# A change to a kernel

A Trainium2 kernel in raw Bass. Each change is traced through the code before it is run; then its result is given, and at the end why.

## The inputs

From the reference program:

~~~python
kernel_name = 'mk_macaron_d1_jaxref_r8_7181f5'
~~~

The reference program's inputs, by name, type and shape:

~~~text
L0_attn_x: float32 [8, 512, 128]
L0_attn_W_q: float32 [128, 128]
L0_attn_W_k: float32 [128, 128]
L0_attn_W_v: float32 [128, 128]
L0_attn_W_o: float32 [128, 128]
L0_ffn_ln1_g: float32 [128]
L0_ffn_ln1_b: float32 [128]
L0_ffn_Wqkv: float32 [128, 384]
L0_ffn_bqkv: float32 [384]
L0_ffn_Wo: float32 [128, 128]
L0_ffn_bo: float32 [128]
L0_ffn_ln2_g: float32 [128]
L0_ffn_ln2_b: float32 [128]
L0_ffn_gate_w: float32 [128, 8]
L0_ffn_W1: float32 [8, 128, 512]
L0_ffn_b1: float32 [8, 512]
L0_ffn_W2: float32 [8, 512, 128]
L0_ffn_b2: float32 [8, 128]
L0_ffn_rW1: float32 [128, 512]
L0_ffn_rb1: float32 [512]
L0_ffn_rW2: float32 [512, 128]
L0_ffn_rb2: float32 [128]
L0_ffn_coef_w: float32 [128, 2]
L0_ffn_coef_b: float32 [2]
~~~

## The kernel

This version passes the check below. Parts that the changes do not touch are left out, as marked.

~~~python
from contextlib import ExitStack
import concourse.bass as bass
# ... lines 3 to 8 stand in the diff
P = 128
BATCH, SEQ, D = 8, 512, 128
HEADS, DH = 16, 8
TOKENS = BATCH * SEQ
TILES = TOKENS // P
TPB = SEQ // P
EXPERTS, FFN = 8, 512
FC = FFN // P
PARTS = 3
EPS = 1e-5
SCALE = float(DH) ** -0.5
Q_SLOTS = [(0, 3), (0, 2), (0, 1)]
K_SLOTS = [0, 0, 0, 1, 1, 2]
SLOT_ROWS = DH * len(K_SLOTS)
# ... lines 23 to 28 stand in the diff
    return ap.unsqueeze(2).to_broadcast([ap.shape[0], ap.shape[1], n])
class Core:
    def __init__(self, nc, ctx, args):
        def sb(name, shape, dt=F32):
            return ctx.enter_context(nc.sbuf_tensor(name, shape, dt))
        self.nc, self.a = nc, args
        self.x_tok = sb("x_tok", [P, TILES, D])
        self.y_tok = sb("y_tok", [P, TILES, D])
        self.x_feat = sb("x_feat", [P, TOKENS])
        self.q_stack = [sb(f"q_stack{i}", [P, HEADS, SEQ], BF16) for i in range(2)]
        self.k_stack = [sb(f"k_stack{i}", [P, HEADS, SEQ], BF16) for i in range(2)]
        self.ident = sb("ident", [P, P])
        self.ones_row = sb("ones_row", [1, P])
        self.w_qkv = sb("w_qkv", [P, 3 * D])
        self.b_qk = sb("b_qk", [P, 2])
        self.b_v = sb("b_v", [1, D])
        self.w_o = sb("w_o", [P, D])
        self.b_o = sb("b_o", [1, D])
# ... lines 47 to 56 stand in the diff
        self.q_dram = dram("q_dram", [BATCH, HEADS, PARTS, DH, SEQ], BF16)
        self.k_dram = dram("k_dram", [BATCH, HEADS, PARTS, DH, SEQ], BF16)
# ... lines 59 to 64 stand in the diff
    def end_layer(self):
        self.nc.clear_and_free_semaphores(self.sems)
        self.nc.all_engine_barrier()
        self.sems = []
def setup(k):
    nc, a = k.nc, k.a
    with ExitStack() as ctx:
# ... lines 72 to 77 stand in the diff
            (k.w_qkv[:], a["w_qkv"]), (k.b_qk[:], a["b_qk"]),
            (k.b_v[:], a["b_v"]), (k.w_o[:], a["w_o"]), (k.b_o[:], a["b_o"]),
# ... lines 80 to 94 stand in the diff
            pool.wait_ge(filled, 1)
            pool.affine_select(out=k.ident[:], in_=k.ident[:], compare_op=ALU.not_equal, fill=1.0,
                               base=0, pattern=[[-1, P]], channel_multiplier=1).then_inc(filled, 1)
            pool.wait_ge(filled, 2)
# ... lines 99 to 114 stand in the diff
    TC = TILES // C
    with ExitStack() as ctx:
        def sb(n, shape):
            return ctx.enter_context(nc.sbuf_tensor(f"{name}_{n}", shape, F32))
        total, var, sd, r, t = (sb(n, [P, TILES]) for n in ("total", "var", "sd", "r", "t"))
        square = sb("square", [P, 2, TC, D])
        done, centered, squared, summed, rooted = (
            k.sem(f"{name}_{n}")
            for n in ("done", "centered", "squared", "summed", "rooted"))
        block = ctx.enter_context(nc.Block())
        @block.scalar
        def _(act):
            for c in range(C):
                act.wait_ge(centered, c + 1)
                if c >= 2:
                    act.wait_ge(summed, c - 1)
                act.activation(square[:, c % 2], dst[:, c * TC:(c + 1) * TC, :],
                               ACT.Square).then_inc(squared, 1)
            act.wait_ge(summed, C + 1)
            act.activation(sd[:], var[:], ACT.Sqrt).then_inc(rooted, 1)
        @block.vector
        def _(dve):
            n = 0
            for c in range(C):
                dve.tensor_reduce(total[:, c * TC:(c + 1) * TC], src[:, c * TC:(c + 1) * TC, :],
                                  AX.X, ALU.add).then_inc(done, 1)
            n += C
            dve.wait_ge(done, n)
            dve.tensor_scalar(total[:], total[:], -1.0 / D, None, ALU.mult).then_inc(done, 1)
            n += 1
            dve.wait_ge(done, n)
            for c in range(C):
                s = slice(c * TC, (c + 1) * TC)
                dve.tensor_tensor(dst[:, s, :], src[:, s, :], bcast_free(total[:, s], D),
                                  ALU.add).then_inc(centered, 1)
            for c in range(C):
                dve.wait_ge(squared, c + 1)
                dve.tensor_reduce(var[:, c * TC:(c + 1) * TC], square[:, c % 2], AX.X,
                                  ALU.add).then_inc(summed, 1)
            dve.wait_ge(summed, C)
            dve.tensor_scalar(var[:], var[:], 1.0 / D, EPS, ALU.mult, ALU.add).then_inc(summed, 1)
            dve.wait_ge(summed, C + 1)
            dve.wait_ge(rooted, 1)
            dve.reciprocal(r[:], sd[:]).then_inc(done, 1)
            for out, x0, x1 in ((t, r, r), (t, t, var)):
                n += 1
                dve.wait_ge(done, n)
                dve.tensor_tensor(out[:], x0[:], x1[:], ALU.mult).then_inc(done, 1)
            n += 1
            dve.wait_ge(done, n)
            dve.tensor_scalar(t[:], t[:], -0.5, 1.5, ALU.mult, ALU.add).then_inc(done, 1)
            n += 1
            dve.wait_ge(done, n)
            dve.tensor_tensor(r[:], r[:], t[:], ALU.mult).then_inc(done, 1)
# ... lines 169 to 171 left out
            for c in range(C):
                s = slice(c * TC, (c + 1) * TC)
                dve.tensor_tensor(dst[:, s, :], dst[:, s, :], bcast_free(r[:, s], D),
                                  ALU.mult).then_inc(done, 1)
            dve.wait_ge(done, n + C)
def to_features(k, src, gain, bias, name):
    nc = k.nc
    with ExitStack() as ctx:
        ps = ctx.enter_context(nc.psum_tensor(f"{name}_ps", [P, BATCH, SEQ], F32))
        turned = k.sem(f"{name}_turned")
        moved = k.sem(f"{name}_moved")
        block = ctx.enter_context(nc.Block())
        @block.tensor
        def _(pe):
            for t in range(TILES):
                last = pe.transpose(ps[:, t // TPB, (t % TPB) * P:(t % TPB + 1) * P], src[:, t, :],
                                    k.ident[:])
                if t % TPB == TPB - 1:
                    last.then_inc(turned, 1)
        @block.scalar
        def _(act):
            for b in range(0, BATCH, 2):
                act.wait_ge(turned, b + 1)
                act.activation(k.x_feat[:, b * SEQ:(b + 1) * SEQ], ps[:, b], ACT.Identity,
                               scale=gain, bias=bias).then_inc(moved, 1)
        @block.vector
        def _(dve):
            for b in range(1, BATCH, 2):
                dve.wait_ge(turned, b + 1)
                dve.tensor_scalar(k.x_feat[:, b * SEQ:(b + 1) * SEQ], ps[:, b], gain, bias,
                                  ALU.mult, ALU.add).then_inc(moved, 1)
            dve.wait_ge(moved, BATCH)
def project(k, rope, name):
    nc = k.nc
    RING = 3
    with ExitStack() as ctx:
        def sb(n, shape, dt=F32):
            return ctx.enter_context(nc.sbuf_tensor(f"{name}_{n}", shape, dt))
        def sem(n):
            return k.sem(f"{name}_{n}")
        ps = ctx.enter_context(nc.psum_tensor(f"{name}_ps", [P, RING, 2, SEQ], F32))
# ... lines 213 to 217 left out
        projected, taken, whole, first, less1, second, third = map(sem, (
# ... lines 219 to 221 left out
        if rope:
            table = sb("table", [P, 2, SEQ])
            turn = sb("turn", [P, 2, 2, SEQ])
            t_loaded, rotated = map(sem, ("t_loaded", "rotated"))
        block = ctx.enter_context(nc.Block())
        items = [(b, s) for b in range(BATCH) for s in range(2)]
        @block.sync
        def _(sp):
            if rope:
                sp.dma_start(table[:], k.a["rope"].rearrange("s p t -> p s t")).then_inc(t_loaded, 16)
                sp.wait_ge(t_loaded, 16)
            for n, (b, s) in enumerate(items):
                sp.wait_ge(third, n + 1)
                for i in range(PARTS):
                    sp.dma_start((k.q_dram, k.k_dram)[s][b, :, i],
                                 part[:, n % 2, i, :]).then_inc(stored[n % 2], 16)
                if s == 1:
                    sp.wait_ge(v_moved, b + 1)
                    sp.dma_start(k.v_dram[b], v_out[:, b % 2].rearrange("p t h w -> p (t h w)")
                                 ).then_inc(v_stored[b % 2], 16)
            for i in range(2):
                sp.wait_ge(stored[i], 16 * PARTS * BATCH)
                sp.wait_ge(v_stored[i], 16 * BATCH // 2)
        @block.tensor
        def _(pe):
            for n, (b, s) in enumerate(items):
# ... lines 248 to 257 left out
                if s == 0:
                    if b >= 2:
                        pe.wait_ge(v_moved, b - 1)
                    for t in range(TPB):
                        out = ps_v[:, b % 2, t * P:(t + 1) * P]
                        xt = x[:, t * P:(t + 1) * P]
                        if rope:
                            last = pe.matmul(out, xt, k.a_w[:, 4, :], start=True, stop=True)
# ... lines 266 to 318 left out
        def _(pool):
            for n in range(len(items)):
                if rope:
                    pool.wait_ge(rotated, n + 1)
                    pool.wait_ge(taken, n + 1)
                    if n >= 2:
                        pool.wait_ge(less1, n - 1)
                    pool.tensor_tensor(full[:, n % 2], turn[:, n % 2, 0], turn[:, n % 2, 1],
                                       ALU.add).then_inc(whole, 1)
                pool.wait_ge(second, n + 1)
                pool.tensor_tensor(part[:, n % 2, 2, :], rest[:, n % 2], part[:, n % 2, 1, :],
                                   ALU.subtract).then_inc(third, 1)
def attend(k, name):
# ... lines 332 to 336 left out
    RING = 3
    TURN = (HM + TPB, MAXES + 1)
    LOADS = len(Q_SLOTS) + len(K_SLOTS)
    with ExitStack() as ctx:
        def sb(n, shape, dt=F32):
            return ctx.enter_context(nc.sbuf_tensor(f"{name}_{n}", shape, dt))
        def pb(n, shape):
            return ctx.enter_context(nc.psum_tensor(f"{name}_{n}", shape, F32))
        def sem(n):
            return k.sem(f"{name}_{n}")
# ... lines 347 to 359 left out
        loaded = [sem("loaded0"), sem("loaded1")]
# ... lines 361 to 368 left out
        block = ctx.enter_context(nc.Block())
# ... lines 370 to 446 left out
        def _(pe):
# ... lines 448 to 471 left out
            def score_keys(r, par, w):
                b2 = r - 1
# ... lines 474 to 481 left out
                for i in range(2):
                    kt = 2 * half + i
                    last = pe.matmul(ps_k[:, w % 2, i], k.k_stack[1 - par][:, head, kt * P:(kt + 1) * P],
                                     k.q_stack[1 - par][:, head, :], start=True, stop=True)
                last.then_inc(k_scored, 1)
            def apply_v(r, par, v, i):
                b2 = r - 1
# ... lines 489 to 496 left out
                for g in range(4):
                    last = pe.matmul(
# ... lines 499 to 503 left out
            def one(r, par, pass1, pass2):
# ... lines 505 to 523 left out
        def _(dve):
            dve.memset(ps_o[:], 0.0).then_inc(o_zeroed, 1)
            def invert(count):
                dve.wait_ge(d_loaded, 16 * GROUPS * count)
                dve.reciprocal(den[:], den[:]).then_inc(d_inverted, 1)
            def one(r, par, pass1, pass2):
                for n in range(MAXES):
                    if pass1:
                        dve.wait_ge(q_scored, MAXES * r + n + 1)
                        dve.tensor_reduce(maxes[:, n:n + 1], ps_q[:, (n + (n >= TURN[0])) % RING], AX.X,
                                          ALU.max).then_inc(q_maxed, 1)
                    if guard_first(r) and n == 12:
                        invert(r - 1)
            rounds(dve, one)
            invert(BATCH)
        @block.scalar
        def _(act):
            def move_o(r, j):
                b2 = r - 1
                act.wait_ge(pv_done, 8 * b2 + 2 * j + 2)
                if j == 0 and guard_first(r):
                    act.wait_ge(o_divided, b2)
                act.copy(o_sb[:, j, :], ps_o[:]).then_inc(o_moved, 1)
            def move_max(r, half, later):
# ... lines 548 to 550 left out
                act.mul(m_row[:], ps_q[0:HM, TURN[half] % RING, 0:P], -1.0).then_inc(m_first, 1)
# ... lines 552 to 556 left out
            def one(r, par, pass1, pass2):
                for h in range(HEADS):
                    if pass2:
                        b2 = r - 1
                        for w in (2 * h, 2 * h + 1):
                            act.wait_ge(k_scored, UNITS * b2 + w + 1)
                            if w % 4 == 0 and (w >= 8 or guard_first(r)):
                                act.wait_ge(pv_done, 8 * b2 + w // 4 - 1)
# ... lines 565 to 576 left out
        def _(pool):
            def split(r, half):
                idx = 2 * r + half
                pool.wait_ge(m_moved, idx + 1)
                pool.tensor_tensor(m_rest[:], m_row[:], m_part[:, half, 0, :],
                                   ALU.subtract).then_inc(m_less, 1)
                pool.tensor_tensor(m_part[:, half, 1, :], m_row[:], m_part[:, half, 0, :],
                                   ALU.subtract).then_inc(m_second, 1)
                pool.wait_ge(m_less, idx + 1)
                pool.wait_ge(m_second, idx + 1)
                pool.tensor_tensor(m_part[:, half, 2, :], m_rest[:], m_part[:, half, 1, :],
                                   ALU.subtract).then_inc(m_split, 1)
            def divide(count):
                pool.wait_ge(n_loaded, 16 * GROUPS * count)
                pool.wait_ge(d_spread, 16 * count)
                pool.tensor_tensor(k.x_feat[:, bass.ds((count - 1) * SEQ, SEQ)], o_num[:], o_den[:],
                                   ALU.mult).then_inc(o_divided, 1)
            def one(r, par, pass1, pass2):
                if guard_first(r):
                    divide(r - 1)
                if pass1:
                    split(r, 0)
                    split(r, 1)
            rounds(pool, one)
            divide(BATCH)
            pool.wait_ge(o_divided, BATCH)
def output(k, w, bias, dst, name):
    nc = k.nc
    with ExitStack() as ctx:
        ps = ctx.enter_context(nc.psum_tensor(f"{name}_ps", [P, BATCH, SEQ], F32))
        multiplied = k.sem(f"{name}_multiplied")
        added = k.sem(f"{name}_added")
        block = ctx.enter_context(nc.Block())
        @block.tensor
        def _(pe):
            for t in range(TILES):
                out = ps[:, t // TPB, (t % TPB) * P:(t % TPB + 1) * P]
                last = pe.matmul(out, k.x_feat[:, t * P:(t + 1) * P], w, start=True, stop=bias is None)
                if bias is not None:
                    last = pe.matmul(out, k.ones_row[:], bias, start=False, stop=True)
                if t % TPB == TPB - 1:
                    last.then_inc(multiplied, 1)
        @block.vector
        def _(dve):
            for b in range(BATCH):
                d = dst[:, b * TPB:(b + 1) * TPB, :].rearrange("p t d -> p (t d)")
# ... lines 623 to 679 stand in the diff
            def link(ins):
                nonlocal n
                n += 1
# ... lines 683 to 802 stand in the diff
        stored = k.sem("stored")
        block = ctx.enter_context(nc.Block())
        @block.sync
        def _(sp):
            sp.dma_start(out.rearrange("b (t p) d -> p (b t) d", p=P), k.x_tok[:]).then_inc(stored, 16)
            sp.wait_ge(stored, 16)
def ffn_layer(k, name):
    layernorm(k, k.x_tok, k.y_tok, f"{name}_outer")
    with k.nc.sbuf_tensor(f"{name}_z", [P, TILES, D], F32) as z:
        layernorm(k, k.y_tok, z, f"{name}_ln1")
        to_features(k, z, k.ln[:, 0:1], k.ln[:, 1:2], f"{name}_t1")
    project(k, False, f"{name}_proj")
    attend(k, f"{name}_att")
    output(k, k.w_o[:], k.b_o[:], k.y_tok, f"{name}_out")
# ... lines 817 to 824 stand in the diff
        layernorm(k, k.x_tok, z, f"{name}_ln")
        to_features(k, z, 1.0, 0.0, f"{name}_t")
    project(k, True, f"{name}_proj")
    attend(k, f"{name}_att")
    output(k, k.a_w[:, 5, :], None, k.x_tok, f"{name}_out")
    k.end_layer()
# ... lines 831 to 838 left out
def rope_tables():
# ... lines 840 to 843 left out
    angles = (pos * freqs.astype(np.float32)).astype(np.float32)
    sin = np.sin(angles).astype(np.float32).T
    cos = np.cos(angles).astype(np.float32).T
    both = np.zeros((2, HEADS, DH // 2, 2, SEQ), np.float32)
    both[0, :, :, 0] = cos
    both[0, :, :, 1] = cos
# ... lines 850 to 855 stand in the diff
    from concourse.bass_utils import run_bass_kernel_spmd
# ... lines 857 to 862 stand in the diff
        "a_w": np.stack([wq.T, swapped(wq).T, wk.T, swapped(wk).T, g["attn_W_v"].T, g["attn_W_o"].T]),
        "rope": rope_tables(),
        "ln": np.stack([g["ffn_ln1_g"], g["ffn_ln1_b"], g["ffn_ln2_g"], g["ffn_ln2_b"]], 1),
# ... lines 866 to 875 stand in the diff
    for name, a in arrays.items():
        feeds[f"in_{name}"] = np.ascontiguousarray(a)
        args[name] = nc.dram_tensor(f"in_{name}", a.shape, F32, kind="ExternalInput").ap()
    out = nc.dram_tensor("out", (BATCH, SEQ, D), F32, kind="ExternalOutput").ap()
    macaron(nc, args, out)
    r = run_bass_kernel_spmd(nc, [feeds], core_ids=[0])
    return r.results[0]["out"]
~~~

## The check

Each version is built for the chip and then run in the instruction-level simulator with its race detector on. The run must end, and the outputs must be finite and agree with the reference within bounds. A version can fail by a data race, a semaphore race, a deadlock, NaN or inf, wrong values, a read of memory that it has not written, or a refusal by the build. The simulator fills memory that was never written with NaN and refuses most reads of bytes that still belong to an earlier tile. The race detector takes semaphore waits and drains, with what follows from them, as order. Queue order serves between TensorE's matmuls and transposes, except in the row-tile case below; on another engine it does not order a compute instruction's write after an earlier compute instruction's read, whatever the distance. It also counts as data races, when nothing orders them, two engines on one PSUM bank and 32-partition quadrant, reads included; two matmuls from different row tiles of one tiling mode into one bank and quadrant; and two Pool instructions in which different Q7 cores both read or both write the same 16 partitions, the cores being counted from each operand's start partition. A wait on an engine's compute instruction covers its earlier compute instructions. Most reads of SBUF or PSUM bytes last written under another tensor's name are refused, padding included.

## Change 1, to the kernel above

~~~diff
--- before.py
+++ after.py
@@ -3,6 +3,8 @@
 from concourse import mybir
 F32 = mybir.dt.float32
 BF16 = mybir.dt.bfloat16
+I32 = mybir.dt.int32
+U32 = mybir.dt.uint32
 ALU = mybir.AluOpType
 ACT = mybir.ActivationFunctionType
 AX = mybir.AxisListType
@@ -23,6 +25,12 @@
 MAX_ROW = 96
 VW = DH + 1
 HALF = HEADS // 2
+ROWS = 256
+SLOTS = TOKENS // ROWS + EXPERTS - 1
+W2_AT = FFN
+B1_AT = W2_AT + FC * D
+B2_AT = B1_AT + FC
+PACK = B2_AT + D
 def guard_first(r):
     return not (isinstance(r, int) and r <= 1)
 def bcast_free(ap, n):
@@ -47,10 +55,14 @@
         self.ln = sb("ln", [P, 4])
         self.a_w = sb("a_w", [P, 6, D])
         self.gate_w = sb("gate_w", [P, EXPERTS + 2])
-        self.gate_b = sb("gate_b", [1, EXPERTS + 2])
-        self.b_down = sb("b_down", [EXPERTS + 1, D])
-        self.w_token = sb("w_token", [P, TILES, EXPERTS + 1])
+        self.gate_b = sb("gate_b", [P, EXPERTS + 2])
+        self.marks = sb("marks", [P, 2, P])
+        self.before_ones = sb("before_ones", [P, P], BF16)
+        self.all_ones = sb("all_ones", [P, P], BF16)
         self.rank = sb("rank", [P, EXPERTS])
+        self.up_to = sb("up_to", [P, EXPERTS, EXPERTS])
+        self.row_marks = sb("row_marks", [P, TOKENS // ROWS])
+        self.slot_marks = sb("slot_marks", [1, SLOTS])
         def dram(name, shape, dt):
             return nc.dram_tensor(name, shape, dt).ap()
         self.sems = []
@@ -59,6 +71,8 @@
         self.v_dram = dram("v_dram", [BATCH, P, TPB * HEADS * VW], F32)
         self.o_dram = dram("o_dram", [P, TPB * SEQ], F32)
         self.d_dram = dram("d_dram", [HEADS, SEQ], F32)
+        self.sorted_dram = dram("sorted_dram", [SLOTS * ROWS, D], F32)
+        self.done_dram = dram("done_dram", [SLOTS * ROWS, D], F32)
     def sem(self, name):
         self.sems.append(self.nc.alloc_semaphore(name))
         return self.sems[-1]
@@ -72,6 +86,8 @@
         loaded = k.sem("loaded")
         zeroed = k.sem("zeroed")
         filled = k.sem("filled")
+        rows_zeroed = k.sem("rows_zeroed")
+        zero = ctx.enter_context(nc.sbuf_tensor("zero", [P, ROWS], F32))
         block = ctx.enter_context(nc.Block())
         loads = [
             (k.x_tok[:], a["x"].rearrange("b (t p) d -> p (b t) d", p=P)),
@@ -80,15 +96,19 @@
             (k.ln[:], a["ln"]),
             (k.a_w[:], a["a_w"].rearrange("w i o -> i w o")),
             (k.gate_w[:, 0:EXPERTS], a["gate_w"]), (k.gate_w[:, EXPERTS:], a["coef_w"]),
-            (k.b_down[0:EXPERTS, :], a["b2"]), (k.b_down[EXPERTS:, :], a["rb2"]),
+            (k.gate_b[:], a["gate_b"]), (k.marks[:], a["ones"]), (k.rank[:], a["rank"]),
+            (k.up_to[:], a["up_to"]), (k.row_marks[:], a["row_marks"]),
+            (k.slot_marks[:], a["slot_marks"]),
         ]
         @block.sync
         def _(sp):
             for dst, src in loads:
                 sp.dma_start(dst, src).then_inc(loaded, 16)
-            sp.wait_ge(zeroed, 3)
-            sp.dma_start(k.gate_b[:, EXPERTS:], a["coef_b"]).then_inc(loaded, 16)
-            sp.wait_ge(loaded, 16 * (len(loads) + 1))
+            sp.wait_ge(zeroed, 2)
+            sp.dma_start(k.sorted_dram.rearrange("(a p r) d -> p a (r d)", p=P, r=2),
+                         zero[:].unsqueeze(1).to_broadcast([P, SLOTS, ROWS])).then_inc(rows_zeroed, 16)
+            sp.wait_ge(loaded, 16 * len(loads))
+            sp.wait_ge(rows_zeroed, 16)
         @block.gpsimd
         def _(pool):
             pool.memset(k.ident[:], 0.0).then_inc(filled, 1)
@@ -99,16 +119,16 @@
         @block.vector
         def _(dve):
             dve.memset(k.ones_row[:], 1.0).then_inc(zeroed, 1)
-            for e in range(EXPERTS):
-                last = dve.memset(k.rank[:, e:e + 1], float(EXPERTS - e))
-            last.then_inc(zeroed, 1)
-            dve.memset(k.gate_b[:], 0.0).then_inc(zeroed, 1)
+            dve.memset(zero[:], 0.0).then_inc(zeroed, 1)
             for t in (*k.q_stack, *k.k_stack):
                 dve.memset(t[:], 0.0).then_inc(zeroed, 1)
-            dve.wait_ge(zeroed, 7)
+            dve.wait_ge(zeroed, 6)
             for t in k.k_stack:
                 dve.memset(t[MAX_ROW:MAX_ROW + PARTS, :, :], 1.0).then_inc(zeroed, 1)
-            dve.wait_ge(zeroed, 9)
+            dve.wait_ge(loaded, 16 * len(loads))
+            dve.tensor_copy(k.before_ones[:], k.marks[:, 0]).then_inc(zeroed, 1)
+            dve.tensor_copy(k.all_ones[:], k.marks[:, 1]).then_inc(zeroed, 1)
+            dve.wait_ge(zeroed, 10)
 def layernorm(k, src, dst, name):
     nc = k.nc
     C = 4
@@ -623,57 +643,219 @@
                 dve.wait_ge(multiplied, b + 1)
                 dve.tensor_tensor(d, d, ps[:, b], ALU.add).then_inc(added, 1)
             dve.wait_ge(added, BATCH)
-def gate(k, name):
+def mixture(k, z, name):
     nc = k.nc
     E = EXPERTS
+    R = ROWS // P
+    W_RING = 4
+    STEP = 4
     with ExitStack() as ctx:
         def sb(n, shape, dt=F32):
             return ctx.enter_context(nc.sbuf_tensor(f"{name}_{n}", shape, dt))
         def sem(n):
             return k.sem(f"{name}_{n}")
-        ps = ctx.enter_context(nc.psum_tensor(f"{name}_ps", [P, TILES, E + 2], F32))
-        ps_t = ctx.enter_context(nc.psum_tensor(f"{name}_pst", [P, 2, SEQ], F32))
-        ps_b = ctx.enter_context(nc.psum_tensor(f"{name}_psb", [P, 4, SEQ], F32))
+        ps_l = ctx.enter_context(nc.psum_tensor(f"{name}_psl", [P, 2, SEQ], F32))
+        ps_h = ctx.enter_context(nc.psum_tensor(f"{name}_psh", [P, FC, SEQ], F32))
+        ps_y = ctx.enter_context(nc.psum_tensor(f"{name}_psy", [P, 2, SEQ], F32))
         logit = sb("logit", [P, TILES, E + 2])
         prob = sb("prob", [P, TILES, E + 2])
         pick = sb("pick", [P, TILES, E])
+        pick16 = sb("pick16", [P, TILES, E], BF16)
         best = sb("best", [P, 2, TILES])
         total = sb("total", [P, 2, TILES])
-        w_row = sb("w_row", [E + 1, 2, SEQ])
-        logits, exped, weighed, turned, w_moved, biased, added, step = map(sem, (
-            "logits", "exped", "weighed", "turned", "w_moved", "biased", "added", "step"))
+        scan = [sb(f"scan{i}", [P, TILES, E]) for i in range(2)]
+        n_tiles = sb("n_tiles", [P, E])
+        ends = sb("ends", [P, E])
+        over = sb("over", [P, E, TOKENS // ROWS])
+        upto = sb("upto", [P, E, E])
+        past = sb("past", [1, SLOTS, E])
+        tile_expert = sb("tile_expert", [1, SLOTS], I32)
+        position = sb("position", [P, TILES], U32)
+        w_best = sb("w_best", [P, TILES])
+        w_res = sb("w_res", [P, TILES])
+        res_bias = sb("res_bias", [P, TILES // 2, D])
+        res = sb("res", [P, PACK])
+        weights = sb("weights", [P, W_RING, PACK])
+        rows_in = sb("rows_in", [P, W_RING, R, D])
+        feat = sb("feat", [P, 2, ROWS])
+        hidden = sb("hidden", [P, 2, FC, SEQ])
+        rows_out = sb("rows_out", [P, W_RING, R, D])
+        gathered = z
+        res_loaded, logits, exped, picked, counted, routed, scattered, res_ready, step = map(sem, (
+            "res_loaded", "logits", "exped", "picked", "counted", "routed", "scattered", "res_ready",
+            "step"))
+        r_bias, r_based, r_up, r_gelu, r_down, r_added = map(sem, (
+            "r_bias", "r_based", "r_up", "r_gelu", "r_down", "r_added"))
+        turned, moved, up, gelu, down, out_moved, summed, halved = map(sem, (
+            "turned", "moved", "up", "gelu", "down", "out_moved", "summed", "halved"))
+        in_loaded, out_stored = ([sem(f"{n}{i}") for i in range(W_RING)]
+                                 for n in ("in_loaded", "out_stored"))
+        fetched = [sem(f"fetched{b}") for b in range(BATCH)]
         block = ctx.enter_context(nc.Block())
         SOFT = [(0, slice(0, E)), (1, slice(E, E + 2))]
+        def w1_of(pack, c):
+            return pack[:, c * P:(c + 1) * P]
+        def w2_of(pack, c):
+            return pack[:, W2_AT + c * D:W2_AT + (c + 1) * D]
+        def b1_of(pack, c):
+            return pack[:, B1_AT + c:B1_AT + c + 1]
+        def over_slots(eng, one, first):
+            turns = SLOTS // STEP
+            for n in range(first, STEP):
+                one(n, n)
+            with eng.Fori(1, turns) as i:
+                for j in range(STEP):
+                    one(STEP * i + j, j)
+            for n in range(turns * STEP, SLOTS):
+                one(n, n % STEP)
+        def over_batches(eng, one, between=None):
+            one(0, 0)
+            if between:
+                between()
+            one(1, 1)
+            with eng.Fori(1, BATCH // 2) as i:
+                one(2 * i, 0)
+                one(2 * i + 1, 1)
+        @block.sync
+        def _(sp):
+            sp.dma_start(res[:], k.a["mlp"][E]).then_inc(res_loaded, 16)
+            def fetch_weights(n, s):
+                e = sp.value_load(tile_expert[0:1, bass.ds(n, 1)], min_val=0, max_val=E - 1)
+                sp.dma_start(weights[:, s, :], k.a["mlp"][bass.ds(e, 1)].rearrange("e p f -> (e p) f")
+                             ).then_inc(in_loaded[s], 16)
+            def fetch_rows(n, s):
+                sp.dma_start(rows_in[:, s], k.sorted_dram[bass.ds(n * ROWS, ROWS), :].rearrange(
+                    "(p r) d -> p r d", r=R)).then_inc(in_loaded[s], 16)
+            def save_rows(n, s):
+                sp.dma_start(k.done_dram[bass.ds(n * ROWS, ROWS), :].rearrange(
+                    "(p r) d -> p r d", r=R), rows_out[:, s]).then_inc(out_stored[s], 16)
+            sp.wait_ge(routed, 2)
+            for n in range(W_RING - 1):
+                fetch_weights(n, n)
+            sp.wait_ge(scattered, 16 * TILES)
+            for n in range(W_RING - 1):
+                fetch_rows(n, n)
+            def one(n, s):
+                before = (s - 1) % W_RING
+                if not isinstance(n, int) or n >= 1:
+                    sp.wait_ge(down, n)
+                if not isinstance(n, int) or n + W_RING - 1 < SLOTS:
+                    fetch_weights(n + W_RING - 1, before)
+                    fetch_rows(n + W_RING - 1, before)
+                if not isinstance(n, int) or n >= 1:
+                    sp.wait_ge(out_moved, n)
+                    save_rows(n - 1, before)
+            over_slots(sp, one, 0)
+            sp.wait_ge(out_moved, SLOTS)
+            save_rows(SLOTS - 1, (SLOTS - 1) % W_RING)
         @block.tensor
         def _(pe):
             for t in range(TILES):
-                pe.matmul(ps[:, t, :], k.x_feat[:, t * P:(t + 1) * P], k.gate_w[:], start=True, stop=False)
-                last = pe.matmul(ps[:, t, :], k.ones_row[:], k.gate_b[:], start=False, stop=True)
+                last = pe.matmul(ps_l[:, 0, t * (E + 2):(t + 1) * (E + 2)], k.x_feat[:, t * P:(t + 1) * P],
+                                 k.gate_w[:], start=True, stop=True)
             last.then_inc(logits, 1)
-            pe.wait_ge(weighed, 1)
-            for b in range(BATCH):
-                if b >= 2:
-                    pe.wait_ge(w_moved, b - 1)
+            def res_up(b):
+                for c in range(FC):
+                    if not isinstance(b, int) or b >= 1:
+                        pe.wait_ge(r_gelu, FC * b - FC + c + 1)
+                    pe.matmul(ps_h[:, c], w1_of(res, c), k.x_feat[:, bass.ds(b * SEQ, SEQ)],
+                              start=True, stop=True).then_inc(r_up, 1)
+            def res_down(b, par):
+                pe.wait_ge(r_gelu, FC * b + FC)
+                if not isinstance(b, int) or b >= 2:
+                    pe.wait_ge(r_added, TPB * b - TPB)
                 for t in range(TPB):
-                    last = pe.transpose(ps_t[0:E + 1, b % 2, t * P:(t + 1) * P],
-                                        k.w_token[:, b * TPB + t, :], k.ident[:])
+                    for c in range(FC):
+                        last = pe.matmul(ps_y[:, par, t * P:(t + 1) * P], hidden[:, par, c, t * P:(t + 1) * P],
+                                         w2_of(res, c), start=(c == 0), stop=(c == FC - 1))
+                last.then_inc(r_down, 1)
+            def count():
+                pe.wait_ge(picked, 1)
+                every = pick16[:].rearrange("p t e -> p (t e)")
+                pe.matmul(ps_l[:, 1, 0:TILES * E], k.before_ones[:], every, start=True, stop=True)
+                pe.matmul(ps_l[:, 1, TILES * E:], k.all_ones[:], every, start=True,
+                          stop=True).then_inc(counted, 1)
+            pe.wait_ge(res_loaded, 16)
+            res_up(0)
+            res_up(1)
+            res_down(0, 0)
+            count()
+            res_up(2)
+            res_down(1, 1)
+            with pe.Fori(1, BATCH // 2 - 1) as i:
+                res_up(2 * i + 1)
+                res_down(2 * i, 0)
+                res_up(2 * i + 2)
+                res_down(2 * i + 1, 1)
+            res_up(BATCH - 1)
+            res_down(BATCH - 2, 0)
+            res_down(BATCH - 1, 1)
+            def turn(n, s):
+                pe.wait_ge(in_loaded[s], 32 * ((n - s) // STEP + 1) if isinstance(n, int)
+                           else 32 * n_turn(n, s) + 32)
+                if not isinstance(n, int) or n >= 2:
+                    pe.wait_ge(moved, n - 1)
+                for r in range(R):
+                    last = pe.transpose(ps_l[:, s % 2, r * P:(r + 1) * P], rows_in[:, s, r, :], k.ident[:])
                 last.then_inc(turned, 1)
-                pe.wait_ge(w_moved, b + 1)
-                if b >= 4:
-                    pe.wait_ge(added, b - 3)
-                for t in range(TPB):
-                    last = pe.matmul(ps_b[:, b % 4, t * P:(t + 1) * P], w_row[:, b % 2, t * P:(t + 1) * P],
-                                     k.b_down[:], start=True, stop=True)
-                last.then_inc(biased, 1)
+            def go_up(n, s):
+                pe.wait_ge(moved, n + 1)
+                for c in range(FC):
+                    if isinstance(n, int) and n < 2:
+                        pe.wait_ge(r_gelu, FC * BATCH)
+                    else:
+                        pe.wait_ge(gelu, FC * n - 2 * FC + c + 1)
+                    at = FC * (s % 2) + c
+                    pe.matmul(ps_h[:, at // 2, at % 2 * ROWS:(at % 2 + 1) * ROWS], w1_of(weights[:, s], c),
+                              feat[:, s % 2, :], start=True, stop=True).then_inc(up, 1)
+            def go_down(n, s):
+                pe.wait_ge(gelu, FC * n + FC)
+                if isinstance(n, int) and n < 2:
+                    pe.wait_ge(r_added, TPB * BATCH)
+                else:
+                    pe.wait_ge(out_moved, n - 1)
+                for r in range(R):
+                    for c in range(FC):
+                        last = pe.matmul(ps_y[:, s % 2, r * P:(r + 1) * P],
+                                         hidden[:, s % 2, c, r * P:(r + 1) * P],
+                                         w2_of(weights[:, s], c), start=(c == 0), stop=(c == FC - 1))
+                last.then_inc(down, 1)
+            def n_turn(n, s):
+                return (n - s) // STEP
+            def one(n, s):
+                if not isinstance(n, int) or n + 1 < SLOTS:
+                    turn(n + 1, (s + 1) % STEP)
+                go_up(n, s)
+                if not isinstance(n, int) or n >= 1:
+                    go_down(n - 1, (s - 1) % STEP)
+            pe.wait_ge(routed, 3)
+            turn(0, 0)
+            over_slots(pe, one, 0)
+            go_down(SLOTS - 1, (SLOTS - 1) % STEP)
         @block.scalar
         def _(act):
-            act.wait_ge(step, 5)
+            act.wait_ge(step, 4)
             act.activation(prob[:], logit[:], ACT.Exp).then_inc(exped, 1)
-            for b in range(BATCH):
-                act.wait_ge(turned, b + 1)
-                if b >= 2:
-                    act.wait_ge(biased, b - 1)
-                act.copy(w_row[:, b % 2, :], ps_t[0:E + 1, b % 2, :]).then_inc(w_moved, 1)
+            act.wait_ge(res_loaded, 16)
+            def res_one(b, par):
+                if not isinstance(b, int) or b >= 2:
+                    act.wait_ge(r_down, b - 1)
+                for c in range(FC):
+                    act.wait_ge(r_up, FC * b + c + 1)
+                    act.activation(hidden[:, par, c, :], ps_h[:, c], ACT.Gelu,
+                                   bias=b1_of(res, c)).then_inc(r_gelu, 1)
+            over_batches(act, res_one)
+            act.wait_ge(r_down, BATCH)
+            def one(n, s):
+                if not isinstance(n, int) or n >= 2:
+                    act.wait_ge(down, n - 1)
+                for c in range(FC):
+                    at = FC * (s % 2) + c
+                    act.wait_ge(up, FC * n + c + 1)
+                    act.activation(hidden[:, s % 2, c, 0:ROWS],
+                                   ps_h[:, at // 2, at % 2 * ROWS:(at % 2 + 1) * ROWS], ACT.Gelu,
+                                   bias=b1_of(weights[:, s], c)).then_inc(gelu, 1)
+            over_slots(act, one, 0)
         @block.vector
         def _(dve):
             n = 0
@@ -683,120 +865,129 @@
                 ins.then_inc(step, 1)
                 dve.wait_ge(step, n)
             dve.wait_ge(logits, 1)
-            link(dve.tensor_copy(logit[:], ps[:]))
             for i, s in SOFT:
-                link(dve.tensor_reduce(best[:, i], logit[:, :, s], AX.X, ALU.max))
-                link(dve.tensor_tensor(logit[:, :, s], logit[:, :, s],
-                                       bcast_free(best[:, i], s.stop - s.start), ALU.subtract))
+                bias = k.gate_b[:, s].unsqueeze(1).to_broadcast([P, TILES, s.stop - s.start])
+                here = ps_l[:, 0, 0:TILES * (E + 2)].rearrange("p (t e) -> p t e", e=E + 2)[:, :, s]
+                if i == 1:
+                    link(dve.tensor_tensor(logit[:, :, s], here, bias, ALU.add))
+                    here = logit[:, :, s]
+                link(dve.tensor_reduce(best[:, i], here, AX.X, ALU.max))
+                dve.tensor_tensor(logit[:, :, s], here, bcast_free(best[:, i], s.stop - s.start),
+                                  ALU.subtract).then_inc(step, 1)
+                n += 1
             dve.wait_ge(exped, 1)
             for i, s in SOFT:
                 link(dve.tensor_reduce(total[:, i], prob[:, :, s], AX.X, ALU.add))
             link(dve.reciprocal(total[:], total[:]))
-            link(dve.tensor_tensor(prob[:, :, E:], prob[:, :, E:], bcast_free(total[:, 1], 2), ALU.mult))
+            dve.tensor_tensor(w_res[:], prob[:, :, E + 1], total[:, 1], ALU.mult).then_inc(res_ready, 1)
+            link(dve.tensor_tensor(best[:, 1], total[:, 0], total[:, 1], ALU.mult))
+            link(dve.tensor_tensor(w_best[:], best[:, 1], prob[:, :, E], ALU.mult))
             rank = k.rank[:].unsqueeze(1).to_broadcast([P, TILES, E])
             link(dve.tensor_scalar(pick[:], prob[:, :, 0:E], 1.0, None, ALU.is_ge))
             link(dve.tensor_tensor(pick[:], pick[:], rank, ALU.mult))
             link(dve.tensor_reduce(best[:, 0], pick[:], AX.X, ALU.max))
             link(dve.tensor_tensor(pick[:], pick[:], bcast_free(best[:, 0], E), ALU.is_equal))
-            link(dve.tensor_tensor(total[:, 0], total[:, 0], prob[:, :, E], ALU.mult))
-            link(dve.tensor_tensor(k.w_token[:, :, 0:E], pick[:], bcast_free(total[:, 0], E), ALU.mult))
-            link(dve.tensor_copy(k.w_token[:, :, E], prob[:, :, E + 1]))
-            dve.sem_inc(weighed, 1)
+            link(dve.tensor_copy(pick16[:], pick[:]))
+            dve.sem_inc(picked, 1)
+            dve.wait_ge(counted, 1)
+            link(dve.tensor_copy(scan[0][:].rearrange("p t e -> p (t e)"), ps_l[:, 1, TILES * E:]))
+            src, dst, shift = scan[0], scan[1], 1
+            while shift < TILES:
+                dve.tensor_copy(dst[:, 0:shift, :], src[:, 0:shift, :]).then_inc(step, 1)
+                n += 1
+                link(dve.tensor_tensor(dst[:, shift:, :], src[:, shift:, :], src[:, 0:TILES - shift, :],
+                                       ALU.add))
+                src, dst, shift = dst, src, 2 * shift
+            every = src[:, TILES - 1, :]
+            link(dve.tensor_tensor(over[:], bcast_free(every, TOKENS // ROWS),
+                                   k.row_marks[:].unsqueeze(1).to_broadcast([P, E, TOKENS // ROWS]),
+                                   ALU.is_gt))
+            link(dve.tensor_reduce(n_tiles[:], over[:], AX.X, ALU.add))
+            link(dve.tensor_tensor(upto[:], n_tiles[:].unsqueeze(1).to_broadcast([P, E, E]), k.up_to[:],
+                                   ALU.mult))
+            link(dve.tensor_reduce(ends[:], upto[:], AX.X, ALU.add))
+            link(dve.tensor_tensor(past[:], ends[0:1, :].unsqueeze(1).to_broadcast([1, SLOTS, E]),
+                                   bcast_free(k.slot_marks[:], E), ALU.is_le))
+            link(dve.tensor_reduce(past[:, :, 0], past[:], AX.X, ALU.add))
+            dve.tensor_scalar(tile_expert[:], past[:, :, 0], float(E - 1), None, ALU.min).then_inc(routed, 1)
+            link(dve.tensor_tensor(ends[:], ends[:], n_tiles[:], ALU.subtract))
+            link(dve.tensor_scalar(ends[:], ends[:], float(ROWS), None, ALU.mult))
+            link(dve.tensor_tensor(dst[:], src[:], ends[:].unsqueeze(1).to_broadcast([P, TILES, E]), ALU.add))
+            link(dve.tensor_tensor(dst[:], dst[:], ps_l[:, 1, TILES * E:].rearrange(
+                "p (t e) -> p t e", e=E), ALU.subtract))
+            link(dve.tensor_tensor(dst[:], dst[:], ps_l[:, 1, 0:TILES * E].rearrange(
+                "p (t e) -> p t e", e=E), ALU.add))
+            link(dve.tensor_tensor(dst[:], dst[:], pick[:], ALU.mult))
+            link(dve.tensor_reduce(best[:, 0], dst[:], AX.X, ALU.add))
+            link(dve.tensor_copy(position[:], best[:, 0]))
+            dve.sem_inc(routed, 2)
+            dve.wait_ge(r_based, 2)
+            def add_res(b, par):
+                dve.wait_ge(r_down, b + 1)
+                for t in range(TPB):
+                    y = k.y_tok[:, bass.ds(b * TPB + t, 1), :].rearrange("p t d -> p (t d)")
+                    dve.scalar_tensor_tensor(out=y, in0=ps_y[:, par, t * P:(t + 1) * P],
+                                             scalar=w_res[:, bass.ds(b * TPB + t, 1)], in1=y,
+                                             op0=ALU.mult, op1=ALU.add).then_inc(r_added, 1)
+            over_batches(dve, add_res)
+            def move_feat(n, s):
+                dve.wait_ge(turned, n + 1)
+                if not isinstance(n, int) or n >= 2:
+                    dve.wait_ge(up, FC * n - FC)
+                dve.tensor_scalar(feat[:, s % 2, :], ps_l[:, s % 2, 0:ROWS], k.ln[:, 2:3], k.ln[:, 3:4],
+                                  ALU.mult, ALU.add).then_inc(moved, 1)
+            def move_out(n, s):
+                dve.wait_ge(down, n + 1)
+                if not isinstance(n, int) or n >= W_RING:
+                    dve.wait_ge(out_stored[s], 16 * ((n - s) // STEP))
+                b2 = weights[:, s, B2_AT:].unsqueeze(1).to_broadcast([P, R, D])
+                dve.tensor_tensor(rows_out[:, s], ps_y[:, s % 2, 0:ROWS].rearrange("p (r d) -> p r d", r=R),
+                                  b2, ALU.add).then_inc(out_moved, 1)
+            def one(n, s):
+                if not isinstance(n, int) or n + 1 < SLOTS:
+                    move_feat(n + 1, (s + 1) % STEP)
+                if not isinstance(n, int) or n >= 1:
+                    move_out(n - 1, (s - 1) % STEP)
+            move_feat(0, 0)
+            over_slots(dve, one, 0)
+            move_out(SLOTS - 1, (SLOTS - 1) % STEP)
+            dve.wait_ge(r_added, TPB * BATCH)
             for b in range(BATCH):
-                d = k.y_tok[:, b * TPB:(b + 1) * TPB, :].rearrange("p t d -> p (t d)")
-                dve.wait_ge(biased, b + 1)
-                dve.tensor_tensor(d, d, ps_b[:, b % 4], ALU.add).then_inc(added, 1)
-            dve.wait_ge(added, BATCH)
-def experts(k, name):
-    nc = k.nc
-    E = EXPERTS + 1
-    RING = 3
-    with ExitStack() as ctx:
-        def sb(n, shape, dt=F32):
-            return ctx.enter_context(nc.sbuf_tensor(f"{name}_{n}", shape, dt))
-        def sem(n):
-            return k.sem(f"{name}_{n}")
-        w1 = sb("w1", [P, E, FFN])
-        w2 = sb("w2", [P, E, FC, D])
-        b1 = sb("b1", [P, E, FC])
-        hidden = sb("hidden", [P, RING, FC, SEQ])
-        ps_h = ctx.enter_context(nc.psum_tensor(f"{name}_psh", [P, 4, SEQ], F32))
-        ps_y = ctx.enter_context(nc.psum_tensor(f"{name}_psy", [P, RING, SEQ], F32))
-        w_loaded = [sem(f"w_loaded{e}") for e in range(E)]
-        b_loaded, up, gelu, down, summed, halved = map(sem, (
-            "b_loaded", "up", "gelu", "down", "summed", "halved"))
-        block = ctx.enter_context(nc.Block())
-        @block.sync
-        def _(sp):
-            sp.dma_start(b1[:], k.a["b1"]).then_inc(b_loaded, 16)
-            for e in range(E):
-                one, two = (k.a["w1"][e], k.a["w2"][e]) if e < E - 1 else (k.a["rw1"], k.a["rw2"])
-                sp.dma_start(w1[:, e, :], one).then_inc(w_loaded[e], 16)
-                sp.dma_start(w2[:, e], two.rearrange("(c p) d -> p c d", p=P)).then_inc(w_loaded[e], 16)
-            for s in w_loaded:
-                sp.wait_ge(s, 32)
-        @block.tensor
-        def _(pe):
-            def go_up(b, e, later):
-                if e < E:
-                    pe.wait_ge(w_loaded[e], 32)
-                for c in range(FC):
-                    n = e * FC + c
-                    if n >= 4 or later:
-                        pe.wait_ge(gelu, E * FC * b + n - 3)
-                    pe.matmul(ps_h[:, c], w1[:, e, c * P:(c + 1) * P],
-                              k.x_feat[:, bass.ds(b * SEQ, SEQ)], start=True, stop=True).then_inc(up, 1)
-            def go_down(b, e, later):
-                pe.wait_ge(gelu, E * FC * b + FC * (e + 1))
-                if e >= RING or later:
-                    pe.wait_ge(summed, (E * b + e - RING + 1) * TPB)
-                for t in range(TPB):
-                    for c in range(FC):
-                        last = pe.matmul(ps_y[:, e % RING, t * P:(t + 1) * P],
-                                         hidden[:, e % RING, c, t * P:(t + 1) * P],
-                                         w2[:, e, c, :], start=(c == 0), stop=(c == FC - 1))
-                last.then_inc(down, 1)
-            def one(b, later):
-                go_up(b, 0, later)
-                for e in range(E):
-                    if e + 1 < E:
-                        go_up(b, e + 1, later)
-                    go_down(b, e, later)
-            one(0, False)
-            with pe.Fori(1, BATCH) as b:
-                one(b, True)
-        @block.scalar
-        def _(act):
-            act.wait_ge(b_loaded, 16)
-            def one(b, later):
-                for e in range(E):
-                    if e >= RING or later:
-                        act.wait_ge(down, E * b + e - RING + 1)
-                    for c in range(FC):
-                        act.wait_ge(up, E * FC * b + e * FC + c + 1)
-                        act.activation(hidden[:, e % RING, c, :], ps_h[:, c], ACT.Gelu,
-                                       bias=b1[:, e, c:c + 1]).then_inc(gelu, 1)
-            one(0, False)
-            with act.Fori(1, BATCH) as b:
-                one(b, True)
-        @block.vector
-        def _(dve):
-            with dve.Fori(0, BATCH) as b:
-                for e in range(E):
-                    dve.wait_ge(down, E * b + e + 1)
-                    if e > 0:
-                        dve.wait_ge(summed, (E * b + e) * TPB)
-                    for t in range(TPB):
-                        y = k.y_tok[:, bass.ds(b * TPB + t, 1), :].rearrange("p t d -> p (t d)")
-                        w = k.w_token[:, bass.ds(b * TPB + t, 1), e]
-                        dve.scalar_tensor_tensor(out=y, in0=ps_y[:, e % RING, t * P:(t + 1) * P], scalar=w,
-                                                 in1=y, op0=ALU.mult, op1=ALU.add).then_inc(summed, 1)
-                dve.wait_ge(summed, (E * b + E) * TPB)
-                y = k.y_tok[:, bass.ds(b * TPB, TPB), :]
-                x = k.x_tok[:, bass.ds(b * TPB, TPB), :]
-                dve.scalar_tensor_tensor(out=x, in0=y, scalar=0.5, in1=x, op0=ALU.mult,
-                                         op1=ALU.add).then_inc(halved, 1)
+                dve.wait_ge(fetched[b], 16 * TPB)
+                for t in range(b * TPB, (b + 1) * TPB):
+                    dve.scalar_tensor_tensor(out=k.y_tok[:, t, :], in0=gathered[:, t, :],
+                                             scalar=w_best[:, t:t + 1], in1=k.y_tok[:, t, :],
+                                             op0=ALU.mult, op1=ALU.add).then_inc(summed, 1)
+                s = slice(b * TPB, (b + 1) * TPB)
+                dve.wait_ge(summed, TPB * (b + 1))
+                dve.scalar_tensor_tensor(out=k.x_tok[:, s, :], in0=k.y_tok[:, s, :], scalar=0.5,
+                                         in1=k.x_tok[:, s, :], op0=ALU.mult, op1=ALU.add
+                                         ).then_inc(halved, 1)
             dve.wait_ge(halved, BATCH)
+        @block.gpsimd
+        def _(pool):
+            pool.wait_ge(res_loaded, 16)
+            pool.wait_ge(res_ready, 1)
+            for i in range(2):
+                s = slice(i * TILES // 2, (i + 1) * TILES // 2)
+                if i:
+                    pool.wait_ge(r_based, i)
+                pool.tensor_tensor(res_bias[:], res[:, B2_AT:].unsqueeze(1).to_broadcast([P, TILES // 2, D]),
+                                   bcast_free(w_res[:, s], D), ALU.mult).then_inc(r_bias, 1)
+                pool.wait_ge(r_bias, i + 1)
+                pool.tensor_tensor(k.y_tok[:, s, :], k.y_tok[:, s, :], res_bias[:],
+                                   ALU.add).then_inc(r_based, 1)
+            pool.wait_ge(routed, 3)
+            for t in range(TILES):
+                pool.indirect_dma_start(k.sorted_dram, bass.IndirectOffsetOnAxis(position[:, t:t + 1], 0),
+                                        z[:, t, :], None).then_inc(scattered, 16)
+            pool.wait_ge(scattered, 16 * TILES)
+            for s in range(W_RING):
+                pool.wait_ge(out_stored[s], 16 * len(range(s, SLOTS, W_RING)))
+            for t in range(TILES):
+                pool.indirect_dma_start(gathered[:, t, :], None, k.done_dram,
+                                        bass.IndirectOffsetOnAxis(position[:, t:t + 1], 0)
+                                        ).then_inc(fetched[t // TPB], 16)
 def store(k, out):
     nc = k.nc
     with ExitStack() as ctx:
@@ -817,8 +1008,7 @@
     with k.nc.sbuf_tensor(f"{name}_z2", [P, TILES, D], F32) as z:
         layernorm(k, k.y_tok, z, f"{name}_ln2")
         to_features(k, z, k.ln[:, 2:3], k.ln[:, 3:4], f"{name}_t2")
-    gate(k, f"{name}_gate")
-    experts(k, f"{name}_moe")
+        mixture(k, z, f"{name}_moe")
     k.end_layer()
 def attention_layer(k, name):
     with k.nc.sbuf_tensor(f"{name}_z", [P, TILES, D], F32) as z:
@@ -850,6 +1040,16 @@
     both[1, :, :, 0] = -sin
     both[1, :, :, 1] = sin
     return both.reshape(2, P, SEQ)
+def marks():
+    import numpy as np
+    f = np.float32
+    return {
+        "ones": np.stack([np.triu(np.ones((P, P), f), 1), np.ones((P, P), f)], 1),
+        "rank": np.tile(np.arange(EXPERTS, 0, -1, dtype=f), (P, 1)),
+        "up_to": np.tile(np.tril(np.ones((EXPERTS, EXPERTS), f)), (P, 1, 1)),
+        "row_marks": np.tile(np.arange(0, TOKENS, ROWS, dtype=f), (P, 1)),
+        "slot_marks": np.arange(SLOTS, dtype=f).reshape(1, SLOTS),
+    }
 def kernel(**inputs):
     import numpy as np
     import concourse.bacc as bacc
@@ -857,6 +1057,9 @@
     g = {n[len("L0_"):]: np.asarray(a) for n, a in inputs.items()}
     def swapped(w):
         return w.reshape(D // 2, 2, D)[:, ::-1].reshape(D, D)
+    def packed(w1, b1, w2, b2):
+        return np.concatenate([w1, w2.reshape(FC, P, D).transpose(1, 0, 2).reshape(P, FC * D),
+                               b1.reshape(FC, P).T, np.tile(b2, (P, 1))], 1)
     wq, wk = g["attn_W_q"], g["attn_W_k"]
     arrays = {
         "x": g["attn_x"],
@@ -866,10 +1069,12 @@
         "w_qkv": g["ffn_Wqkv"], "b_qk": g["ffn_bqkv"][:2 * D].reshape(2, D).T,
         "b_v": g["ffn_bqkv"][2 * D:].reshape(1, D),
         "w_o": g["ffn_Wo"], "b_o": g["ffn_bo"].reshape(1, D),
-        "gate_w": g["ffn_gate_w"], "coef_w": g["ffn_coef_w"], "coef_b": g["ffn_coef_b"].reshape(1, 2),
-        "w1": g["ffn_W1"], "b1": np.stack([*g["ffn_b1"], g["ffn_rb1"]]).reshape(EXPERTS + 1, FC, P).transpose(2, 0, 1), "w2": g["ffn_W2"], "b2": g["ffn_b2"],
-        "rw1": g["ffn_rW1"], "rw2": g["ffn_rW2"],
-        "rb2": g["ffn_rb2"].reshape(1, D),
+        "gate_w": g["ffn_gate_w"], "coef_w": g["ffn_coef_w"],
+        "gate_b": np.tile(np.concatenate([np.zeros(EXPERTS, np.float32), g["ffn_coef_b"]]), (P, 1)),
+        "mlp": np.stack([packed(w1, b1, w2, b2) for w1, b1, w2, b2 in zip(
+            [*g["ffn_W1"], g["ffn_rW1"]], [*g["ffn_b1"], g["ffn_rb1"]],
+            [*g["ffn_W2"], g["ffn_rW2"]], [*g["ffn_b2"], g["ffn_rb2"]])]),
+        **marks(),
     }
     nc = bacc.Bacc("TRN2", target_bir_lowering=False, num_devices=1)
     feeds, args = {}, {}
~~~

### Trace

1. The diff, in order.
- Constants: `ROWS`=256, `SLOTS`=4096/256+7=23, `W2_AT`=512, `B1_AT`=1024, `B2_AT`=1028, `PACK`=1156.
- `Core`: `gate_b` becomes [P,10]; `marks`, `before_ones`, `all_ones`, `up_to`, `row_marks`, `slot_marks`, `sorted_dram` and `done_dram` are added; `b_down` and `w_token` go.
- `setup`: new loads, a zero fill of `sorted_dram`, new `zeroed` counts, two bf16 copies.
- `gate` and `experts` become `mixture`: PSUM `ps_l` (2 banks), `ps_h` (4), `ps_y` (2); rings of four slots; many semaphores; indirect DMAs.
- `ffn_layer` calls `mixture` while `z` is live. The host side packs weights and builds marks.

2. Space. The base tensors are x_tok, y_tok and x_feat at 49152 bytes, and four stacks at 65536, together 114688. The small ones of the old part (ident to b_o) add about 4128, and the `ln` to `slot_marks` group about 5216, giving 124032. `z` brings 140416. In `mixture`, the items before `res_bias` take about 8704, then 8192 + 4624 + 18496 + 4096 + 2048 + 16384 + 4096 = 57936, so 66640. The total is 207056, against about 208 KiB. It fits. PSUM is 2+4+2 = 8 banks, exactly full.

3. Setup counts. DVE increments `zeroed` for `ones_row` and `zero` (2), four stacks (6), two row memsets (8), two copies (10). `sp.wait_ge(zeroed, 2)` therefore covers `zero`. The copies read `k.marks` after `dve.wait_ge(loaded, 16 * len(loads))`, which is the full total of that semaphore, so no partial mix of DMA increments can meet it. The fill has shapes [P,23,256] on both sides. `sp.wait_ge(rows_zeroed, 16)` closes it.

4. Logits. PE writes `ps_l[:, 0, t*10:(t+1)*10]`, 320 columns, single matmuls with start=True. The Trainium skill's PSUM page says such a start clears bits and not data, so earlier columns remain. DVE waits `logits` 1.

5. The softmax counts on `step`. Trip i=0 has no bias add: `link(dve.tensor_reduce(best[:, i], ...))` makes step 1, and the subtraction with `.then_inc(step, 1)` makes 2. Trip i=1: `link(dve.tensor_tensor(logit[:, :, s], here, bias, ALU.add))` makes 3, the reduce makes 4, the subtraction of columns 8:10 makes 5. Does ScalarE wait for the last one? The line is `act.wait_ge(step, 4)`, followed by `act.activation(prob[:], logit[:], ACT.Exp)`, which reads all ten columns. At step 4 only the reduce is finished. The subtraction that writes `logit[:, :, 8:10]` may be in flight. Nothing else orders ScalarE after it: `act.wait_ge(res_loaded, 16)` comes after the Exp and concerns a DMA. This is an unordered write and read of the same SBUF bytes, a data race on every schedule as the detector counts order.

6. Routing. `before_ones` is `triu(…, 1)` as stationary operand, so output row m sums k<m, an exclusive prefix. The scan shifts 1,2,4,8,16 and ends with the inclusive sum in `src`. The position is base + inclusive − tile total + prefix, as intended. `routed` goes 1 and then 3 through `dve.sem_inc(routed, 2)`, which follows linked waits; SP's wait for 2 and PE's for 3 are met there. `tile_expert` is written before that increment, so SP's `value_load` is ordered.

7. Slot loop trip counts. `turns` = 5; n = 0..3 static, 4..19 in `Fori`, 20..22 static. At n=19 SP fetches 22; at 20 the condition n+3<23 is false. Four slots agree: n+3 goes to (n−1)%4. The end is consistent: PE waits `in_loaded[s]` at 32 per use, and that count covers both weights and rows.

8. Do the slot matmuls share a bank with a reader? `at = FC * (s % 2) + c`, and the destination is `ps_h[:, at // 2, at % 2 * ROWS:...]`. For n=0: c=0 goes to bank 0 columns 0:256, c=1 to bank 0 columns 256:512. Matmul c=0 increments `up` to 1, and ScalarE, after `act.wait_ge(up, FC * n + c + 1)`, reads bank 0. For c=1 PE waits only `r_gelu` at 32, already met. At n=2, c=1 it waits `gelu` for 8−8+2 = 2, an old value. So PE writes one half of the bank while ScalarE may read the other. The skill's PSUM page keys collisions on bank and quadrant, disjoint columns included. This is a second fault, of the same class.

9. Is the weight slot free when it is refilled? SP at n=1 does `sp.wait_ge(down, n)` and then `fetch_weights(4, 0)`; only afterwards comes `sp.wait_ge(out_moved, n)`. DVE's `move_out(0, 0)` waits `down` 1 as well and then reads `b2 = weights[:, s, B2_AT:]` of slot 0. Both are released by the same value, and no line orders the DMA write after the read. A third race. The `b1` readers are safe, since `down` follows `gelu`.

10. The rest. `feat` is refilled after `up` 4n−4, which covers go_up(n−2). `ps_l` is rewritten after `moved` n−1. `rows_out` waits on `out_stored`. The gather into `z` follows full `scattered` and `out_stored` waits, so `z` is no longer being read. `y_tok` is written by Pool before `r_based` 2, which DVE awaits. No cycle among the waits shows up, and no operand seen is illegal: Pool touches only SBUF, and value_load reads SBUF.

11. Weighing. Build limits appear respected and the counts end. The first fault met is the Exp read of `logit` one increment early; the PSUM bank sharing in `ps_h` and the refill of `weights` before `move_out` follow. All are data races, so the forecast is that the race detector refuses this version.

Verdict before the run: it fails with a data race (chance of passing: 3 in 100).

### Result

The version failed with a data race.

~~~text
RaceCondition: Single-core race (core 0)
READ(f0_moe_logit) without proper synchronization with prior op WRITE(f0_moe_logit) which is DVE instruction #638, but this READ is only synchronized with DVE instructions through #637.
Prior Instruction I-6761 : DVE TensorTensor wait:S[f0_moe_step]>=4 out=[dt.float32@f0_moe_logit_set+8:[[320, 128], [10, 32], [1, 2]]] in=[dt.float32@f0_moe_logit_set+8:[[320, 128], [10, 32], [1, 2]], dt.float32@f0_moe_best_set+32:[[64, 128], [1, 32], [0, 2]]] op=AluOpType.subtract  update:S[f0_moe_step]++1
Current Instruction I-6527 : ACT Activation wait:S[f0_moe_step]>=4 out=[dt.float32@f0_moe_prob_set:[[320, 128], [1, 320]]] in=[dt.float32@f0_moe_logit_set:[[320, 128], [1, 320]], 0, 1, 0] func=ActivationFunctionType.Exp  update:S[f0_moe_exped]++1
~~~

## Trying a fix

Step 5 already found this. The message's Exp, `wait:S[f0_moe_step]>=4`, is synchronized only through DVE #637, while #638 is the last subtraction on `logit`. The change's `act.wait_ge(step, 4)` must be 5. Steps 8 and 9, also holding, are mended too.

~~~diff
--- before.py
+++ after.py
@@ -740,9 +740,9 @@
                 if not isinstance(n, int) or n >= 1:
                     sp.wait_ge(down, n)
+                    sp.wait_ge(out_moved, n)
                 if not isinstance(n, int) or n + W_RING - 1 < SLOTS:
                     fetch_weights(n + W_RING - 1, before)
                     fetch_rows(n + W_RING - 1, before)
                 if not isinstance(n, int) or n >= 1:
-                    sp.wait_ge(out_moved, n)
                     save_rows(n - 1, before)
             over_slots(sp, one, 0)
@@ -802,10 +802,9 @@
                 pe.wait_ge(moved, n + 1)
                 for c in range(FC):
-                    if isinstance(n, int) and n < 2:
+                    if isinstance(n, int) and n < 1:
                         pe.wait_ge(r_gelu, FC * BATCH)
                     else:
-                        pe.wait_ge(gelu, FC * n - 2 * FC + c + 1)
-                    at = FC * (s % 2) + c
-                    pe.matmul(ps_h[:, at // 2, at % 2 * ROWS:(at % 2 + 1) * ROWS], w1_of(weights[:, s], c),
+                        pe.wait_ge(gelu, FC * n - FC + c + 1)
+                    pe.matmul(ps_h[:, c, 0:ROWS], w1_of(weights[:, s], c),
                               feat[:, s % 2, :], start=True, stop=True).then_inc(up, 1)
             def go_down(n, s):
@@ -835,5 +834,5 @@
         @block.scalar
         def _(act):
-            act.wait_ge(step, 4)
+            act.wait_ge(step, 5)
             act.activation(prob[:], logit[:], ACT.Exp).then_inc(exped, 1)
             act.wait_ge(res_loaded, 16)
@@ -851,8 +850,7 @@
                     act.wait_ge(down, n - 1)
                 for c in range(FC):
-                    at = FC * (s % 2) + c
                     act.wait_ge(up, FC * n + c + 1)
                     act.activation(hidden[:, s % 2, c, 0:ROWS],
-                                   ps_h[:, at // 2, at % 2 * ROWS:(at % 2 + 1) * ROWS], ACT.Gelu,
+                                   ps_h[:, c, 0:ROWS], ACT.Gelu,
                                    bias=b1_of(weights[:, s], c)).then_inc(gelu, 1)
             over_slots(act, one, 0)
~~~

Count 5 includes the last subtraction. Each slot chunk now has its own `ps_h` bank, rewritten only after the previous slot's `gelu` on it, and `out_moved` n precedes the weight refill. The new waits depend only on work issued earlier, so no cycle appears, and no space is added. The remaining risk is a hidden fault in the indirect DMAs or in the register-valued loop waits. A pass is more likely than not. Chance of passing: 79 in 100.

The patched version stopped with an error in the simulator.

~~~text
RuntimeError: an output partially overlaps an input of the same instruction, and the engine reads and writes as it goes rather than reading the whole input first, so it would read bytes it has already written. Use disjoint tensors, an exact alias, or a layout whose writes trail its reads.
~~~

### A second try, on top of the first

The run stopped on another fault, and the `logit` race is not reported again: that one appears gone, and had hidden this one. The message names no instruction, so the line is found from the code. `link(dve.tensor_reduce(past[:, :, 0], past[:], AX.X, ALU.add))`, added by the change, reads all `SLOTS` times `E` elements of `past` and writes 23 sums at every eighth element of the same tensor. Output and input share bytes without being an exact alias. The other printed in-place operations of `mixture`, on `logit`, `total`, `pick`, `ends`, `dst`, `y_tok` and `x_tok`, use one pattern for output and overlapping input. A repair can give the sums disjoint bytes and let `tile_expert` read them there. A small tensor of its own does this and leaves the order unchanged.

~~~diff
--- before.py
+++ after.py
@@ -670,4 +670,5 @@
         upto = sb("upto", [P, E, E])
         past = sb("past", [1, SLOTS, E])
+        past_sum = sb("past_sum", [1, SLOTS])
         tile_expert = sb("tile_expert", [1, SLOTS], I32)
         position = sb("position", [P, TILES], U32)
@@ -907,6 +908,6 @@
             link(dve.tensor_tensor(past[:], ends[0:1, :].unsqueeze(1).to_broadcast([1, SLOTS, E]),
                                    bcast_free(k.slot_marks[:], E), ALU.is_le))
-            link(dve.tensor_reduce(past[:, :, 0], past[:], AX.X, ALU.add))
-            dve.tensor_scalar(tile_expert[:], past[:, :, 0], float(E - 1), None, ALU.min).then_inc(routed, 1)
+            link(dve.tensor_reduce(past_sum[:], past[:], AX.X, ALU.add))
+            dve.tensor_scalar(tile_expert[:], past_sum[:], float(E - 1), None, ALU.min).then_inc(routed, 1)
             link(dve.tensor_tensor(ends[:], ends[:], n_tiles[:], ALU.subtract))
             link(dve.tensor_scalar(ends[:], ends[:], float(ROWS), None, ALU.mult))
~~~

The reduce now writes a tensor that shares no byte with its input, and the linked wait still orders the read for `tile_expert`. The new tensor needs 92 bytes per partition, about 96 with padding, against nearly 6000 free by step 2, and no count changes. What remains is that the slot loops and indirect DMAs, perhaps not yet reached, hide a further fault. Their waits were recounted without finding one, so a pass is likelier than not. Chance of passing: 80 in 100.

The patched version passed the check.

The pass confirms that the separate sum tensor removes the refusal and that the three ordering repairs together satisfy the detector; the patched version was not run on a chip. It cures both reported faults. The bank and refill hunks were tested only together with others, so neither is proven alone. Given up are the two half-bank sets of `ps_h`, and the fetch of weights and rows ahead of `move_out`.

## Why change 1 failed

The check's rule decides the first fault: only waits and drains, with what follows from them, order ScalarE after a VectorE write. Before the change the copy, two reduces and two subtractions in `gate` made five increments, which matched its `act.wait_ge(step, 5)`.

The second fault is the simulator's own rule: it refuses an output that partially overlaps an input of the same instruction where it judges that the engine, reading and writing as it goes, would read bytes it has already written. The old version had no `past` reduce. In ascending order sum j lands at element 8j, after elements 8j to 8j+7 have been read, so the runs show a refusal, not wrong sums on a chip. For this fault the separate sum tensor may do no more than quiet the check.

For the first fault a chip is exposed. The Trainium skill's architecture page says that engines run in parallel, synchronise only through semaphores, and that unsynced access to the same memory is a real hazard. Exp could take coefficient logits before the maximum is subtracted, and the softmax over columns 8 and 9 could mix shifted and unshifted values (not run).

The trace in hindsight. Step 5 decided it, and the first message confirms it. The counts hold on recount: 207056 bytes, `zeroed` at 10, fetch of slot index 22 at n=19, `gelu` 8−8+2 = 2.

The first run stopped at the first race, so steps 8 and 9 were never reported by a message of their own. Both hold against the code. The patched version gives each chunk its own bank and puts `sp.wait_ge(out_moved, n)` before `fetch_weights`.

Step 10's "no operand seen is illegal" missed the in-place `past[:, :, 0]` reduce. The simulator refused a partial overlap, and the run passed once that reduce alone was given another output. The verdict of a data race was right.

To carry over. When a wait rests on a hand-counted semaphore, above all where a loop's trips increment it unequally, recount every increment up to the last write of the bytes that another engine's wait is meant to cover. Then compare each output pattern with the inputs of its own instruction: an overlap that is not an exact alias can be refused.
